# A change to a kernel

A Trainium2 kernel in Tile for eight cores. Each change is traced through the code before it is run; then its result is given, and at the end why.

## The inputs

From the reference program:

~~~python
kernel_name = 'mk_flamingo_gated_d1_seqx_r8_8b3bd0'
~~~

The reference program's inputs, by name, type and shape, before any split over the cores:

~~~text
x: bfloat16 [2, 256, 256]
ctx_512: bfloat16 [2, 512, 64]
g_xattn: bfloat16 [1]
g_ffn: bfloat16 [1]
L0_xattn_Wq: bfloat16 [256, 256]
L0_xattn_Wkv_expand: bfloat16 [512, 64]
L0_xattn_Wout: bfloat16 [256, 256]
L0_ffn_router_weight: bfloat16 [64, 256]
L0_ffn_gate_up_proj: bfloat16 [64, 256, 192]
L0_ffn_down_proj: bfloat16 [64, 96, 256]
~~~

## The kernel

This version passes the check below.

~~~python
import numpy as np
import ml_dtypes
from concourse import mybir
import concourse.bass as bass
BF = mybir.dt.bfloat16
F32 = mybir.dt.float32
F16 = mybir.dt.float16
F32R = mybir.dt.float32r
ACT = mybir.ActivationFunctionType
ALU = mybir.AluOpType
AX = mybir.AxisListType
GROUPS = [list(range(8))]
NEG = -1.0e30
def input_shard_spec():
    core = ("core_a", "core_b", "hbm")
    return {
        "x": ("core_a", ("core_b", "hbm"), None),
        "ctx_512": ("core_a", None, None),
        "L0_ffn_gate_up_proj": (core, None, None),
        "L0_ffn_down_proj": (core, None, None),
    }
SELM, THR, HM, T1 = 0, 128, 144, 148
SEL, ESEL, TRI, LOW, PERM, T2 = 0, 32, 160, 224, 288, 544
def _tables():
    p = np.arange(128)
    row = np.arange(64)
    tok = 4 * (row % 16) + row // 16
    a = np.zeros((128, T1), ml_dtypes.bfloat16)
    a[:, SELM : SELM + 128] = (p[None, :] % 32) == (p[:, None] % 32)
    thr = np.zeros((128, 2, 4), np.float32)
    for half in range(2):
        for b in range(4):
            thr[:, half, b] = 64 * b + tok[32 * half + p % 32]
    a[:, THR:HM] = thr.reshape(128, 8).view(ml_dtypes.bfloat16)
    a[:, HM:T1] = 0.25 * (((p[:, None] // 16) % 4) == np.arange(4)[None, :])
    b = np.zeros((128, T2), ml_dtypes.bfloat16)
    b[:, SEL : SEL + 32] = (p[:, None] % 32) == np.arange(32)[None, :]
    b[:, ESEL : ESEL + 128] = p[:, None] == (p // 16)[None, :]
    b[0:64, TRI : TRI + 64] = tok[:, None] <= tok[None, :]
    b[64, TRI : TRI + 64] = -128.0
    b[65, TRI : TRI + 64] = -0.5
    core = np.arange(8)
    b[:, LOW : LOW + 64] = -1.0 * (core[None, :] < core[:, None]).reshape(1, 64)
    for half in range(2):
        b[0:64, PERM + 128 * half : PERM + 128 * half + 32] = row[:, None] == tok[None, 32 * half : 32 * half + 32]
    c = np.zeros((128, 400), ml_dtypes.bfloat16)
    c[0:4, 0:128] = (p[None, :] // 32) == np.arange(4)[:, None]
    huge = np.zeros((4, 4, 68), np.float32)
    huge[:, :, 64:68] = 2.0**126 * (1 - np.eye(4))[:, None, :]
    c[0:4, 128:400] = huge.reshape(4, 272)
    return a, b, c
def kernel(tc, ins, outs):
    nc = tc.nc
    out = outs[0]
    x, ctx = ins["x"], ins["ctx_512"]
    wq, wkv, wo = ins["L0_xattn_Wq"], ins["L0_xattn_Wkv_expand"], ins["L0_xattn_Wout"]
    wr, wgu, wd = ins["L0_ffn_router_weight"], ins["L0_ffn_gate_up_proj"], ins["L0_ffn_down_proj"]
    t1, t2, t3 = _tables()
    tab1_d = nc.inline_tensor(t1, name="tab1")
    tab3_d = nc.inline_tensor(t3, name="tab3")
    tab2_d = nc.inline_tensor(t2, name="tab2")
    with (
        tc.sbuf_pool(name="sb", bufs=1) as sb,
        tc.psum_pool(name="ps", bufs=1) as ps,
        tc.manual_schedule(),
    ):
        def S(shape, dt, name):
            return sb.tile(shape, dt, name=name)
        def P(name, shape, dt, bank):
            return ps.tile(shape, dt, name=name, tag=f"bank{bank}", bufs=1)
        xh = [S([128, 8, 2, 32], BF, f"xh{h}") for h in range(2)]
        tots = S([64, 8, 1], F32, "tots")
        wv = S([8, 8, 64], BF, "wv")
        yr = S([128, 4, 9, 32], BF, "yr")
        fin = [S([128, 8, 32], BF, f"fin{t}") for t in range(4)]
        shared = [a[:] for a in xh] + [tots[:], wv[:], yr[:]] + [a[:] for a in fin]
        with tc.collective(replica_groups=GROUPS, shared_outs=shared, sems=14) as cc:
            def send(i, dst, src, **pattern):
                inc = cc.remote_dma_broadcast_einops(dst, src, remote_sem=cc.sems[i], **pattern)
                cc.wait_inc(cc.sems[i], inc, acquire=[dst])
            wm = S([128, 512], BF, "wm")
            nc.vector.memset(wm[:], 0.0)
            def warm(dst, n=1, start=False):
                for _ in range(n):
                    nc.tensor.matmul(dst, wm[:, 0:128], wm[:, 0 : dst.shape[-1]], start=start, stop=True, skip_group_check=True)
            x_s = S([64, 256], BF, "x_s")
            nc.sync.dma_start(out=x_s[:], in_=x[0, :, :])
            wq_s = S([128, 2, 256], BF, "wq_s")
            nc.scalar.dma_start(out=wq_s[:], in_=wq[:, :].rearrange("(t p) i -> p t i", p=128))
            tab1 = S([128, T1], BF, "tab1_s")
            nc.scalar.dma_start(out=tab1[:], in_=tab1_d[:, :])
            wkv_s = S([128, 4, 64], BF, "wkv_s")
            nc.sync.dma_start(out=wkv_s[:], in_=wkv[:, :].rearrange("(t p) i -> p t i", p=128))
            ctx_s = S([128, 2, 64], BF, "ctx_s")
            nc.sync.dma_start(out=ctx_s[:], in_=ctx[0, 0:256, :].rearrange("(t p) l -> p t l", p=128))
            gx_s = S([128, 2], BF, "gx_s")
            nc.sync.dma_start(out=gx_s[:, 0:1], in_=ins["g_xattn"][:].partition_broadcast(128))
            nc.sync.dma_start(out=gx_s[:, 1:2], in_=ins["g_ffn"][:].partition_broadcast(128))
            wo_s = S([128, 2, 256], BF, "wo_s")
            nc.sync.dma_start(out=wo_s[:], in_=wo[:, :].rearrange("(t p) i -> p t i", p=128))
            tab2 = S([128, T2], BF, "tab2_s")
            nc.sync.dma_start(out=tab2[:], in_=tab2_d[:, :])
            tab3 = S([128, 400], BF, "tab3_s")
            nc.sync.dma_start(out=tab3[:], in_=tab3_d[:, :])
            wr_s = S([64, 256], BF, "wr_s")
            nc.sync.dma_start(out=wr_s[:], in_=wr[:, :])
            wgu_s = S([128, 2, 2, 768], BF, "wgu_s")
            for k in range(2):
                for gu in range(2):
                    nc.sync.dma_start(
                        out=wgu_s[:, k, gu].rearrange("p (e i) -> p e i", e=8),
                        in_=wgu[:, k * 128 : (k + 1) * 128, gu * 96 : gu * 96 + 96].rearrange("e p i -> p e i"),
                    )
            wd_s = S([128, 6, 256], BF, "wd_s")
            nc.sync.dma_start(out=wd_s[:], in_=wd[:, :, :].rearrange("e i h -> (e i) h").rearrange("(p t) h -> p t h", p=128))
            ident = S([128, 128], BF, "ident")
            one = S([128, 128], BF, "one")
            nc.gpsimd.memset(one[:], 1.0)
            nc.gpsimd.affine_select(
                ident[:], one[:], [[-1, 128]], ALU.is_equal, 0.0, base=0, channel_multiplier=1
            )
            ident32 = S([32, 32], F32, "ident32")
            mhalf = S([64, 1], F32, "mhalf")
            nc.gpsimd.memset(mhalf[:], -0.5)
            st1 = S([64, 9], F32, "st1")
            st2 = [S([32, 9], F32, f"st2{X}") for X in range(2)]
            for st in [st1] + st2:
                nc.gpsimd.memset(st[:, 6:8], 0.0)
                nc.gpsimd.memset(st[:, 8:9], 256e-5)
            kio = S([128, 256], BF, "kio")
            nc.gpsimd.iota(kio[:], [[1, 256]], base=0, channel_multiplier=0, allow_small_or_imprecise_dtypes=True)
            va = S([128, 2, 4, 68], BF, "va")
            nc.gpsimd.memset(va[:, :, :, 64:68], 1.0)
            pid = nc.gpsimd.partition_id()
            nc.vector.bn_stats(st1[:, 0:6], x_s[:])
            mv1 = S([64, 2], F32, "mv1")
            nc.vector.bn_aggr(mv1[:], st1[:])
            rstd1 = S([64, 1], F32, "rstd1")
            nc.gpsimd.tensor_tensor(rstd1[:], mv1[:, 1:2], mhalf[:], ALU.pow)
            thr = S([128, 2], F32, "thr")
            nc.gpsimd.tensor_copy(
                thr[:], tab1[:, THR:HM].bitcast(F32).rearrange("p (h b) -> p h b", h=2)[:, :, bass.ds(pid % 4, 1)].rearrange("p h b -> p (h b)")
            )
            nc.gpsimd.tensor_scalar(ident32[:], ident[0:32, 0:32], -1.0, None, ALU.mult)
            m01 = S([128, 128], BF, "m01")
            nc.gpsimd.memset(m01[:], 0.0)
            nc.gpsimd.memset(m01[64:66, 0:64], 1.0)
            wt = S([128, 128], BF, "wt")
            nc.gpsimd.memset(wt[:], 0.0)
            om = [S([128, 4, 4, 16], BF, f"om{t}") for t in range(2)]
            hTr = S([128, 2, 128], F16, "hTr")
            nx = [S([128, 256], F32, f"nx{X}") for X in range(2)]
            dg = [S([128, 32], F32, f"dg{X}") for X in range(2)]
            oT = [S([128, 2, 128], BF, f"oT{X}") for X in range(2)]
            for X in range(2):
                nc.gpsimd.memset(oT[X][:], 0.0)
                nc.gpsimd.memset(dg[X][:], 0.0)
                nc.gpsimd.memset(nx[X][:], 0.0)
            nc.gpsimd.memset(hTr[:, :, 64:128], 0.0)
            low = S([64, 8], BF, "low")
            nc.gpsimd.tensor_copy(low[:], tab2[0:64, LOW : LOW + 64].rearrange("p (c r) -> p c r", c=8)[:, bass.ds(pid, 1), :].rearrange("p c r -> p (c r)"))
            mask = S([128, 2, 256], BF, "mask")
            def make_mask(half):
                nc.vector.tensor_scalar(mask[:, half, :], kio[:], thr[:, half : half + 1], NEG, ALU.is_gt, ALU.mult)
            fill = P("wm_p", [128, 512], F32, 3)[:]
            warm(fill, 6, True)
            wqT_p = [P(f"wqT_p{k}", [128, 256], BF, (5, 2)[k]) for k in range(2)]
            wkT_p = P("wkT_p", [64, 256], BF, 6)
            wvT_p = P("wvT_p", [64, 256], BF, 7)
            ctxT_p = P("ctxT_p", [64, 256], BF, 4)
            for k in range(2):
                for t in range(2):
                    nc.tensor.transpose(
                        wqT_p[k][:, t * 128 : (t + 1) * 128], wq_s[:, t, k * 128 : (k + 1) * 128], ident[:]
                    )
            for t in range(2):
                nc.tensor.transpose(wkT_p[:, t * 128 : (t + 1) * 128], wkv_s[:, t, :], ident[:])
            for t in range(2):
                nc.tensor.transpose(ctxT_p[:, t * 128 : (t + 1) * 128], ctx_s[:, t, :], ident[:])
            wkT = S([64, 256], BF, "wkT")
            wvT = S([64, 256], BF, "wvT")
            ctxT = S([64, 256], BF, "ctxT")
            wqT = [S([128, 256], BF, f"wqT{k}") for k in range(2)]
            xn = S([64, 256], BF, "xn")
            xnT = S([128, 2, 64], BF, "xnT")
            kT = [S([128, 256], BF, f"kT{t}") for t in range(2)]
            qb = [S([128, 2, 4, 32], BF, f"qb{X}") for X in range(2)]
            nc.scalar.copy(wqT[0][:], wqT_p[0][:])
            nc.vector.tensor_scalar(xn[:], x_s[:], mv1[:, 0:1], rstd1[:], ALU.subtract, ALU.mult)
            nc.scalar.copy(wkT[:], wkT_p[:])
            nc.vector.tensor_copy(wqT[1][:], wqT_p[1][:])
            xnT_p = P("xnT_p", [128, 2, 64], BF, 5)
            for k in range(2):
                nc.tensor.transpose(xnT_p[:, k, :], xn[:, k * 128 : (k + 1) * 128], ident[0:64, 0:64])
            for t in range(2):
                nc.tensor.transpose(wvT_p[:, t * 128 : (t + 1) * 128], wkv_s[:, 2 + t, :], ident[:])
            nc.scalar.copy(ctxT[:], ctxT_p[:])
            make_mask(0)
            nc.vector.tensor_copy(
                xnT[:].rearrange("p k (t j) -> p k t j", t=4), xnT_p[:].rearrange("p k (j t) -> p k t j", t=4)
            )
            make_mask(1)
            nc.scalar.copy(wvT[:], wvT_p[:])
            s_p = {}
            def add_mask(n):
                s_p[n] = P(f"s_p{n}", [128, 256], F32, n)
                rows = slice(64 * (n % 2), 64 * (n % 2) + 32)
                nc.tensor.matmul(
                    s_p[n][:], tab1[rows, SELM : SELM + 128], mask[rows, n // 4, :], start=True, stop=False, skip_group_check=True
                )
            def scores(X, i):
                rows = slice(64 * (i % 2), 64 * (i % 2) + 64)
                nc.tensor.matmul(
                    s_p[4 * X + i][:],
                    qb[X][rows, i // 2].rearrange("p a q -> p (a q)"),
                    kT[i // 2][rows, :],
                    start=False,
                    stop=True,
                    skip_group_check=True,
                )
            kT_p = [P(f"kT_p{t}", [128, 256], F32, (6, 4)[t]) for t in range(2)]
            qT_p = P("qT_p", [128, 2, 64], F32, 5)
            def keys(t):
                nc.tensor.matmul(kT_p[t][:], wkT[:, t * 128 : (t + 1) * 128], ctxT[:], start=True, stop=True)
            add_mask(0)
            add_mask(1)
            keys(0)
            for t in range(2):
                for k in range(2):
                    nc.tensor.matmul(
                        qT_p[:, t, :], wqT[k][:, t * 128 : (t + 1) * 128], xnT[:, k, :], start=(k == 0), stop=(k == 1)
                    )
            keys(1)
            v_p = P("v_p", [128, 2, 256], F32, 7)
            for kt in range(2):
                nc.tensor.matmul(v_p[:, kt, :], ctxT[:, kt * 128 : (kt + 1) * 128], wvT[:], start=True, stop=True)
            nc.scalar.copy(kT[0][:], kT_p[0][:])
            nc.scalar.copy(kT[1][:], kT_p[1][:])
            for X, t, n in ((0, 0, 1), (0, 1, 1), (1, 0, 2)):
                nc.vector.tensor_tensor(
                    qb[X][:, t : t + n],
                    qT_p[:, t : t + n, 32 * X : 32 * X + 32].unsqueeze(2).broadcast_to([128, n, 4, 32]),
                    tab1[:, HM : HM + 4].unsqueeze(1).unsqueeze(3).broadcast_to([128, n, 4, 32]),
                    ALU.mult,
                )
            tg = S([128, 2], F32, "tg")
            nc.scalar.activation(tg[:], gx_s[:], ACT.Tanh)
            nc.scalar.activation(
                va[:, :, :, 0:64], v_p[:].rearrange("p t (a c) -> p t a c", a=4), ACT.Copy, scale=tg[:, 0:1]
            )
            scores(0, 0)
            scores(0, 1)
            add_mask(2)
            add_mask(3)
            scores(0, 2)
            scores(0, 3)
            woT = S([128, 2, 256], BF, "woT")
            add_mask(4)
            add_mask(5)
            add_mask(6)
            add_mask(7)
            for i in range(4):
                scores(1, i)
            warm(s_p[7][:], 2)
            nm = [S([128, 1], F32, f"nm{n}") for n in range(8)]
            p_s = [S([128, 256], BF, f"p_s{n}") for n in range(8)]
            pT = [S([128, 2, 2, 128], BF, f"pT{n}") for n in range(4)]
            rc = [S([128, 4, 4], F32, f"rc{X}") for X in range(2)]
            y_p, o_p, pT_ps, oT_ps = {}, {}, {}, {}
            def neg_max(X, i):
                n = 4 * X + i
                nc.vector.tensor_reduce(nm[n][:], s_p[n][:], AX.X, ALU.max, negate=True)
            def exps(X, i):
                n = 4 * X + i
                nc.scalar.activation(p_s[n][:], s_p[n][:], ACT.Exp, bias=nm[n][:])
            def trans(X, m, bank):
                pT_ps[X, m] = P(f"pT_p{X}{m}", [128, 2, 2, 128], BF, bank)
                for a in range(2):
                    for kt in range(2):
                        nc.tensor.transpose(
                            pT_ps[X, m][:, a, kt, :], p_s[4 * X + 2 * m + a][:, kt * 128 : (kt + 1) * 128], ident[:]
                        )
            def trans_one(n, bank):
                p = P(f"pT_q{n}", [128, 2, 128], BF, bank)
                for kt in range(2):
                    nc.tensor.transpose(p[:, kt, :], p_s[n][:, kt * 128 : (kt + 1) * 128], ident[:])
                nc.vector.tensor_copy(pT[n // 2][:, n % 2], p[:])
            def values(X, i):
                for kt in range(2):
                    nc.tensor.matmul(
                        o_p[X][:, i, :],
                        pT[2 * X + i // 2][:, i % 2, kt, :],
                        va[:, kt, i, :],
                        start=False,
                        stop=(kt == 1),
                        skip_group_check=True,
                    )
            def clear(X, bank):
                o_p[X] = P(f"o_p{X}", [128, 4, 68], F32, bank)
                nc.tensor.matmul(
                    o_p[X][:].rearrange("p i c -> p (i c)"), tab3[:, 0:128], tab3[:, 128:400], start=True, stop=False, skip_group_check=True
                )
            def denominators(X):
                nc.vector.reciprocal(rc[X][:], o_p[X][:, :, 64:68])
            def scale_o(X):
                nc.vector.tensor_tensor(
                    om[X][:],
                    o_p[X][:, :, 0:64].rearrange("p i (a c) -> p i a c", a=4),
                    rc[X][:].unsqueeze(3).broadcast_to([128, 4, 4, 16]),
                    ALU.mult,
                )
            def project(X, bank):
                oT_ps[X] = P(f"oT_p{X}", [128, 2, 32], F32, bank)
                for t in range(2):
                    nc.tensor.matmul(
                        oT_ps[X][:, t, :],
                        om[X][:, 2 * t : 2 * t + 2].rearrange("p i a c -> p (i a c)"),
                        tab2[:, SEL : SEL + 32],
                        start=True,
                        stop=True,
                    )
            def residual(X, bank):
                y_p[X] = P(f"y_p{X}", [128, 512], F32, bank)
                nc.tensor.matmul(
                    y_p[X][:, 0:256], tab2[0:64, PERM + 128 * X : PERM + 128 * X + 128], x_s[:], start=True, stop=False
                )
            def output(X):
                for t in range(2):
                    nc.tensor.matmul(y_p[X][:, 0:256], oT[X][:, t, :], woT[:, t, :], start=False, stop=(t == 1))
            for i in range(4):
                neg_max(0, i)
                exps(0, i)
            neg_max(1, 0)
            trans(0, 0, 0)
            neg_max(1, 1)
            nc.scalar.copy(pT[0][:], pT_ps[0, 0][:])
            warm(s_p[7][:], 1)
            trans_one(2, 1)
            trans_one(3, 2)
            exps(1, 0)
            exps(1, 1)
            neg_max(1, 2)
            exps(1, 2)
            neg_max(1, 3)
            exps(1, 3)
            fill = P("fill1", [128, 512], F32, 1)[:]
            warm(fill, 1, True)
            clear(0, 3)
            for i in range(4):
                values(0, i)
            denominators(0)
            scale_o(0)
            woT_p = P("woT_p", [128, 2, 256], BF, 0)
            for t in range(2):
                for o in range(2):
                    nc.tensor.transpose(
                        woT_p[:, t, o * 128 : (o + 1) * 128], wo_s[:, o, t * 128 : (t + 1) * 128], ident[:]
                    )
            nc.scalar.copy(woT[:], woT_p[:])
            scrap = S([64, 1], F32, "scrap")
            nc.scalar.activation(scrap[:], mhalf[:], ACT.Silu)
            trans(1, 0, 4)
            residual(0, 2)
            nc.vector.tensor_copy(pT[2][:], pT_ps[1, 0][:])
            project(0, 1)
            nc.vector.tensor_copy(oT[0][:, :, 0:32], oT_ps[0][:])
            trans(1, 1, 6)
            nc.vector.tensor_copy(pT[3][:], pT_ps[1, 1][:])
            clear(1, 5)
            values(1, 0)
            values(1, 1)
            output(0)
            values(1, 2)
            values(1, 3)
            residual(1, 0)
            dummy = P("dummy", [128, 512], F32, 7)[:]
            warm(dummy, 2, True)
            mv2 = [S([32, 2], F32, f"mv2{X}") for X in range(2)]
            rstd2 = [S([32, 1], F32, f"rstd2{X}") for X in range(2)]
            hT = [S([128, 2, 32], BF, f"hT{X}") for X in range(2)]
            hT_ps = {}
            yx = [y_p[X][0:32, 0:256] for X in range(2)]
            def stats(X):
                nc.vector.bn_stats(st2[X][:, 0:6], yx[X])
            def moments(X):
                nc.vector.bn_aggr(mv2[X][:], st2[X][:])
                nc.gpsimd.tensor_tensor(rstd2[X][:], mv2[X][:, 1:2], mhalf[0:32], ALU.pow)
                nc.scalar.activation(nx[X][0:32], yx[X], ACT.Identity, bias=mv2[X][:, 0:1], scale=-1.0)
            def normal(X):
                nc.vector.tensor_scalar(dg[X][0:32], ident32[:], rstd2[X][:], None, ALU.mult)
            def turn(X, bank):
                hT_ps[X] = P(f"hT_p{X}", [128, 2, 32], F32, bank)
                for k in range(2):
                    nc.tensor.matmul(
                        hT_ps[X][:, k, :], nx[X][:, k * 128 : (k + 1) * 128].bitcast(F32R), dg[X][:].bitcast(F32R), start=True, stop=True
                    )
            def spread(X):
                def local():
                    nc.scalar.copy(hTr[:, :, 32 * X : 32 * X + 32], hT_ps[X][:])
                if X == 1:
                    local()
                nc.scalar.copy(hT[X][:], hT_ps[X][:])
                send(X, xh[X][:].rearrange("p r k c -> p r (k c)"), hT[X][:].rearrange("p k c -> p (k c)"), repeat="R p f -> S p R f")
                if X == 0:
                    local()
            def keep(X):
                x1b = S([32, 256], BF, f"x1b{X}")
                nc.scalar.copy(x1b[:], yx[X])
                send(
                    (2, 13)[X],
                    yr[:, 2 * X : 2 * X + 2, 8, :],
                    x1b[:],
                    rearrange="R (t j) (S f) -> S (R j) t f",
                    sizes={"t": 2, "f": 32},
                )
            stats(0)
            denominators(1)
            moments(0)
            scale_o(1)
            project(1, 4)
            nc.scalar.copy(oT[1][:, :, 0:32], oT_ps[1][:])
            normal(0)
            turn(0, 1)
            output(1)
            warm(dummy, 1, True)
            wrT_p = P("wrT_p", [128, 2, 64], BF, 5)
            for k in range(2):
                nc.tensor.transpose(wrT_p[:, k, :], wr_s[:, k * 128 : (k + 1) * 128], ident[0:64, 0:64])
            wrT = S([128, 2, 64], F16, "wrT")
            spread(0)
            nc.scalar.mul(wrT[:], wrT_p[:], 0.5)
            stats(1)
            moments(1)
            keep(0)
            warm(dummy, 2, True)
            wb = S([128, 512], BF, "wb")
            hrs, hs = {}, {}
            gu_ps = {}
            def gate_up(n, first=0, last=4):
                hf, i = divmod(n, 6)
                if first == 0:
                    gu_ps[n] = P(f"gu_p{n}", [128, 2, 256], F32, (1, 3, 4, 5, 6, 0)[n % 6])
                for m in range(first, last):
                    gu, k = divmod(m, 2)
                    nc.tensor.matmul(
                        gu_ps[n][:, gu, :],
                        wgu_s[:, k, gu, i::6],
                        xh[hf][:, :, k, :].rearrange("p r (t j) -> p t r j", t=2),
                        start=(k == 0),
                        stop=(k == 1),
                    )
            sgs = {}
            def gate(n):
                sgs[n] = sb.tile([128, 256], BF, name="sg", bufs=4)
                nc.scalar.activation(sgs[n][:], gu_ps[n][:, 0, :], ACT.Silu)
            ups = {}
            def gate_copy(n):
                if n % 2 == 0 or n == 1:
                    sgs[n - n % 2] = sb.tile([128, 2, 256], BF, name="sg2", bufs=3)
                    ups[n - n % 2] = sb.tile([128, 2, 256], BF, name="up2", bufs=3)
                m = n - n % 2
                nc.scalar.activation(sgs[m][:, n % 2, :], gu_ps[n][:, 0, :], ACT.Silu)
                nc.scalar.copy(ups[m][:, n % 2, :], gu_ps[n][:, 1, :])
            def hidden(n):
                if n // 2 not in hrs:
                    hrs[n // 2] = sb.tile([128, 2, 256], BF, name="hr", bufs=6)
                return hrs[n // 2]
            def mul(n):
                nc.vector.tensor_tensor(hidden(n)[:, n % 2, :], gu_ps[n][:, 1, :], sgs[n][:], ALU.mult)
            def mul1(n):
                nc.vector.tensor_tensor(hidden(n)[:, n % 2], ups[n - n % 2][:, n % 2], sgs[n - n % 2][:, n % 2], ALU.mult)
            def mul2(n, engine):
                engine.tensor_tensor(hidden(n)[:], ups[n][:], sgs[n][:], ALU.mult)
            def weigh(m, engine=nc.vector):
                hf = m // 3
                h = sb.tile([128, 2, 256], BF, name="h", bufs=6)
                engine.tensor_tensor(
                    h[:], hrs[m][:], wb[:, 256 * hf : 256 * hf + 256].unsqueeze(1).broadcast_to([128, 2, 256]), ALU.mult
                )
                hs[m] = h
            outv = out.rearrange("b s f -> (b s) f").rearrange("(p t) f -> t p f", t=4)
            def down(t, banks):
                hf, tt = divmod(t, 2)
                ys = S([128, 256], BF, f"ys{t}")
                width = 256 // len(banks)
                for a, bank in enumerate(banks):
                    yt = P(f"yt{t}{a}", [128, width], F32, bank)
                    cols = slice(a * width, a * width + width)
                    for i in (2, 3, 0, 1, 4, 5) if t > 1 else range(6):
                        nc.tensor.matmul(
                            yt[:],
                            hs[3 * hf + i // 2][:, i % 2, tt * 128 : (tt + 1) * 128],
                            wd_s[:, i, cols],
                            start=(i == (2 if t > 1 else 0)),
                            stop=(i == 5),
                        )
                    nc.scalar.copy(ys[:, cols], yt[:])
                send(5 + t, yr[:, t, 0:8, :], ys[:], rearrange="R p (S f) -> S p R f")
            def finish(t):
                zb = S([128, 32], BF, f"zb{t}")
                with nc.allow_low_precision("output dtype"):
                    nc.vector.tensor_reduce(zb[:], yr[:, t].rearrange("p r f -> p f r"), AX.X, ALU.add)
                send(9 + t, fin[t][:], zb[:], repeat="R p f -> S p R f")
                nc.sync.dma_start(out=outv[t], in_=fin[t][:].rearrange("p r f -> p (r f)"))
            gate_up(0)
            gate_up(1, 0, 2)
            normal(1)
            turn(1, 7)
            gate_up(1, 2)
            gate(0)
            spread(1)
            keep(1)
            mul(0)
            gate_up(2, 0, 2)
            lg_p = [P(f"lg_p{a}", [128, 64], F32, (7, 2)[a]) for a in range(2)]
            for a in range(2):
                for k in range(2):
                    nc.tensor.matmul(lg_p[a][:], hTr[:, k, :], wrT[:, k, :], start=(k == 0), stop=(k == 1))
            gate_up(2, 2)
            top = S([64, 8], F32, "top")
            nc.vector.max(top[:], lg_p[0][0:64])
            u = S([64, 64], F32, "u")
            nc.scalar.activation(u[:], lg_p[1][0:64], ACT.Tanh, bias=top[:, 0:1], scale=-1.0)
            lr = S([64, 64], F32, "lr")
            nc.vector.match_replace(lr[:], top[:], lg_p[0][0:64], -3.0e38)
            nc.vector.tensor_scalar(m01[0:64, 0:64], lr[:], -1.0e38, None, ALU.is_le)
            den = S([64, 64], F32, "den")
            nc.vector.tensor_scalar(den[:], u[:], 1.0, None, ALU.add)
            nc.vector.reciprocal(den[:], den[:])
            gate_up(3)
            gate_up(4, 0, 2)
            cT_p = P("cT_p", [128, 64], F32, 2)
            nc.tensor.matmul(cT_p[:], m01[:], tab2[:, TRI : TRI + 64], start=True, stop=True)
            tot = S([64, 1], F32, "tot")
            nc.vector.tensor_scalar(tot[:], cT_p[0:64, 63:64], 128.5, None, ALU.add)
            send(3, tots[:], tot[:], repeat="R p f -> S p R f")
            wun = S([64, 64], F32, "wun")
            ws = S([64, 1], F32, "ws")
            nc.vector.scalar_tensor_tensor(wun[:], den[:], -0.5, m01[0:64, 0:64], ALU.add, ALU.mult, accum_out=ws[:])
            wrc = S([64, 1], F32, "wrc")
            nc.vector.reciprocal(wrc[:], ws[:])
            nc.vector.tensor_scalar(wt[0:64, 0:64], wun[:], wrc[:], tg[0:64, 1:2], ALU.mult, ALU.mult)
            gate_copy(1)
            gate_copy(2)
            gate_copy(3)
            gate_up(4, 2)
            gate_up(5)
            mul1(1)
            mul1(2)
            gate_copy(4)
            gate_copy(5)
            gate_up(6)
            gate_up(7, 0, 2)
            wT_p = P("wT_p", [128, 128], BF, 7)
            nc.tensor.transpose(wT_p[:], wt[:], ident[:])
            gate_up(7, 2)
            off = S([64, 8], F32, "off")
            noff = S([64, 1], F32, "noff")
            nc.vector.scalar_tensor_tensor(
                off[:], tots[:].rearrange("p r c -> p (r c)"), 1.0, low[:], ALU.mult, ALU.mult, accum_out=noff[:]
            )
            wT = S([64, 64], BF, "wT")
            nc.vector.tensor_copy(wT[:], wT_p[0:64, 0:64])
            wk = S([64, 64], BF, "wk")
            nc.vector.scalar_tensor_tensor(wk[:], cT_p[0:64], noff[:], wT[:], ALU.is_le, ALU.mult)
            send(4, wv[:], wk[:], rearrange="R (S a) c -> S a R c")
            mul2(4, nc.gpsimd)
            mul1(3)
            gate(6)
            gate(7)
            mul(6)
            mul(7)
            gate_up(8)
            gate(8)
            mul(8)
            gate_up(9)
            gate(9)
            mul(9)
            gate_up(10, 0, 1)
            wb_p = P("wb_p", [128, 512], F32, 7)
            nc.tensor.matmul(
                wb_p[:],
                tab2[0:8, ESEL : ESEL + 128],
                wv[:].rearrange("a r (t j) -> a t r j", t=4),
                start=True,
                stop=True,
            )
            nc.scalar.copy(wb[:, 0:256], wb_p[:, 0:256])
            nc.scalar.copy(wb[:, 256:512], wb_p[:, 256:512])
            gate_up(10, 1)
            gate_up(11)
            weigh(0)
            weigh(1)
            weigh(2)
            weigh(3, nc.gpsimd)
            gate(10)
            gate(11)
            mul(10)
            weigh(4)
            mul(11)
            weigh(5)
            down(0, (2,))
            down(1, (7,))
            down(2, (1,))
            finish(0)
            down(3, (3, 4))
            finish(1)
            finish(2)
            finish(3)
~~~

## The check

Each version is built for the chip and then run in the instruction-level simulator with its race detector on. The run must end, and the outputs must be finite and agree with the reference within bounds. A version can fail by a data race, a semaphore race, a deadlock, NaN or inf, wrong values, a read of memory that it has not written, or a refusal by the build. The simulator fills memory that was never written with NaN and refuses most reads of bytes that still belong to an earlier tile. Tile gives a tile its slot at its first write; tiles of one tag take their slots in the order in which the code first writes them, while other ready work may be reordered; a deadlock over slots is found when the kernel is built.

## Change 1, to the kernel above

~~~diff
--- before.py
+++ after.py
@@ -87,12 +87,12 @@
             nc.sync.dma_start(out=x_s[:], in_=x[0, :, :])
             wq_s = S([128, 2, 256], BF, "wq_s")
             nc.scalar.dma_start(out=wq_s[:], in_=wq[:, :].rearrange("(t p) i -> p t i", p=128))
-            tab1 = S([128, T1], BF, "tab1_s")
-            nc.scalar.dma_start(out=tab1[:], in_=tab1_d[:, :])
+            ctx_s = S([128, 2, 64], BF, "ctx_s")
+            nc.scalar.dma_start(out=ctx_s[:], in_=ctx[0, 0:256, :].rearrange("(t p) l -> p t l", p=128))
             wkv_s = S([128, 4, 64], BF, "wkv_s")
             nc.sync.dma_start(out=wkv_s[:], in_=wkv[:, :].rearrange("(t p) i -> p t i", p=128))
-            ctx_s = S([128, 2, 64], BF, "ctx_s")
-            nc.sync.dma_start(out=ctx_s[:], in_=ctx[0, 0:256, :].rearrange("(t p) l -> p t l", p=128))
+            tab1 = S([128, T1], BF, "tab1_s")
+            nc.sync.dma_start(out=tab1[:], in_=tab1_d[:, :])
             gx_s = S([128, 2], BF, "gx_s")
             nc.sync.dma_start(out=gx_s[:, 0:1], in_=ins["g_xattn"][:].partition_broadcast(128))
             nc.sync.dma_start(out=gx_s[:, 1:2], in_=ins["g_ffn"][:].partition_broadcast(128))
@@ -163,7 +163,8 @@
             def make_mask(half):
                 nc.vector.tensor_scalar(mask[:, half, :], kio[:], thr[:, half : half + 1], NEG, ALU.is_gt, ALU.mult)
             fill = P("wm_p", [128, 512], F32, 3)[:]
-            warm(fill, 6, True)
+            warm(fill, 5, True)
+            warm(fill[:, 0:384], 1, True)
             wqT_p = [P(f"wqT_p{k}", [128, 256], BF, (5, 2)[k]) for k in range(2)]
             wkT_p = P("wkT_p", [64, 256], BF, 6)
             wvT_p = P("wvT_p", [64, 256], BF, 7)
@@ -194,13 +195,15 @@
                 nc.tensor.transpose(xnT_p[:, k, :], xn[:, k * 128 : (k + 1) * 128], ident[0:64, 0:64])
             for t in range(2):
                 nc.tensor.transpose(wvT_p[:, t * 128 : (t + 1) * 128], wkv_s[:, 2 + t, :], ident[:])
-            nc.scalar.copy(ctxT[:], ctxT_p[:])
-            make_mask(0)
+            nc.vector.tensor_copy(ctxT[:], ctxT_p[:])
             nc.vector.tensor_copy(
                 xnT[:].rearrange("p k (t j) -> p k t j", t=4), xnT_p[:].rearrange("p k (j t) -> p k t j", t=4)
             )
+            make_mask(0)
             make_mask(1)
             nc.scalar.copy(wvT[:], wvT_p[:])
+            tg = S([128, 2], F32, "tg")
+            nc.scalar.activation(tg[:], gx_s[:], ACT.Tanh)
             s_p = {}
             def add_mask(n):
                 s_p[n] = P(f"s_p{n}", [128, 256], F32, n)
@@ -222,14 +225,14 @@
             qT_p = P("qT_p", [128, 2, 64], F32, 5)
             def keys(t):
                 nc.tensor.matmul(kT_p[t][:], wkT[:, t * 128 : (t + 1) * 128], ctxT[:], start=True, stop=True)
-            add_mask(0)
-            add_mask(1)
             keys(0)
             for t in range(2):
                 for k in range(2):
                     nc.tensor.matmul(
                         qT_p[:, t, :], wqT[k][:, t * 128 : (t + 1) * 128], xnT[:, k, :], start=(k == 0), stop=(k == 1)
                     )
+            add_mask(0)
+            add_mask(1)
             keys(1)
             v_p = P("v_p", [128, 2, 256], F32, 7)
             for kt in range(2):
@@ -243,8 +246,6 @@
                     tab1[:, HM : HM + 4].unsqueeze(1).unsqueeze(3).broadcast_to([128, n, 4, 32]),
                     ALU.mult,
                 )
-            tg = S([128, 2], F32, "tg")
-            nc.scalar.activation(tg[:], gx_s[:], ACT.Tanh)
             nc.scalar.activation(
                 va[:, :, :, 0:64], v_p[:].rearrange("p t (a c) -> p t a c", a=4), ACT.Copy, scale=tg[:, 0:1]
             )
~~~

### Trace

1. The diff, hunk by hunk.
 - Loads: `ctx_s` moves to the scalar queue and `tab1` to the sync queue, with names, shapes and sources unchanged.
 - Warm-up: six 512-column matmuls in bank 3 become five of 512 and one on `fill[:, 0:384]`.
 - Copies: the `ctxT` copy goes from scalar to vector, `make_mask(0)` moves behind the `xnT` copy, and the `tg` tile and its Tanh move up behind the `wvT` copy.
 - PE: `add_mask(0)` and `add_mask(1)` move behind `keys(0)` and the four q matmuls (banks 0, 1, 6, 5).
 - The old `tg` lines go.

2. Do the swapped loads still come before their readers? `ctx_s` is first read by `nc.tensor.transpose(ctxT_p...)`; `tab1` by the gpsimd `thr` copy, then by `add_mask` and the `qb` multiply. All follow both `dma_start` lines under the same Python names. The loads are plain bf16 copies. The Trainium skill's DMA page allows a plain load from either SP or ACT, and warns that completion is not FIFO per issuing engine. No reader relies on queue order here: each read depends on its tile's write, and Tile generates that wait. Closed.

3. Is the short warm-up legal? `warm` takes `dst.shape[-1]` = 384 and reads `wm[:, 0:384]`, inside 512 and zeroed by the memset. Output is 384 fp32 = 1536 bytes, within one 2 KiB bank. Nothing reads `wm_p`. Bank 3 is next taken by `s_p3`, whose `add_mask(3)` has `start=True`, so leftover bits do not matter. Closed.

4. Can vector perform the `ctxT` copy? `ctxT_p` is `[64, 256]` BF in bank 4, written whole by two 128-column transposes. The skill's PSUM page lets VectorE read any dtype there; it is the only tensor input and the output is SBUF bf16. Each transpose has unit step and even runs, so its pairs land aligned. Bytes of `ctxT` match the scalar copy's. Bank 4's other users, `kT_p1` and `s_p4`, wait for that tile's release. Closed.

5. Does the new vector order make a cycle? Vector runs `xn`, `wqT[1]`, `ctxT`, `xnT`, mask 0, mask 1, `qb`. PE runs the wqT, wkT and ctxT transposes, then xnT, wvT, `keys(0)`, q, masks, `keys(1)`, `v_p`.
 - `ctxT` needs only transposes that precede xnT on PE.
 - `xnT` needs the xnT transposes, which need `xn` and bank 5 freed by scalar's `wqT[0]` copy, the first in this run of copies.
 - The masks need `kio` and `thr`; gpsimd's `thr` needs `tab1` and `pid`, and queues after `rstd1`, fed by the early `mv1`. None of these waits on masks or later PE work.
 Closed without a cycle.

6. Does the PE reorder block a slot?
 - `keys(0)` takes bank 6 after scalar's `wkT` copy, and needs vector's `ctxT`, earlier than the masks.
 - `qT_p` takes bank 5 after vector's `xnT` copy.
 - `add_mask(0)` and `(1)` take banks 0 and 1 for the first time, and need vector's mask 0.
 - `keys(1)` takes bank 4 after `ctxT`; `v_p` takes bank 7 after scalar's `wvT`.
 - Scalar's following work is Tanh, which needs only `gx_s`, then the `kT` copies.
 In every tag, the tile order is unchanged: bank 5 `wqT_p0, xnT_p, qT_p, s_p5`; bank 6 `wkT_p, kT_p0, s_p6`. Closed.

7. Do the moved masks harm an accumulation? `add_mask(0)` clears bits in bank 0 and `add_mask(1)` in bank 1; q groups sit in bank 5 and are finished (t=0: k=0,1; t=1: k=0,1) before them. `scores(0, 0)` and `scores(0, 1)` use `start=False` and still come after the masks. For n=2..7 nothing moved. Mask operands at rows 0:32 and 64:96 use separate banks, so row tiles never share one with each other; the neighbours `qT_p` and `kT_p1` are in banks 5 and 4. Closed.

8. Is `tg` intact? It is written from `gx_s` columns 0 and 1, both loaded earlier, and read by the `va` scale and later by `wt`. One definition remains, ahead of both. The skill's ScalarE page warns of a wrong result from a missing table set, but says a compiler pass places each load, so Tanh's earlier place costs at most a switch. Closed.

9. Forecast: nothing found. The riskiest access is vector's read of `ctxT_p` feeding `keys(0)`; it is closed by the waits that Tile generates, with its transposes already ahead on PE. Collective sends and their semaphores are untouched, so the version should pass.

Verdict before the run: it passes the check (chance of passing: 96 in 100).

### Result

The version passed the check.

## Why change 1 passed

A near version failed with a data race:

~~~text
   bass_rust.RaceCondition: Serialization hazard on a cycle of cores: each core sends the next a remote DMA, all can be in flight at once, and on each core one crossbar transpose can be in flight together with the DMA that arrives and the one it sends.
   core 0 > core 1: I-112 (complete once core 1's semaphore $255 >= 14); core 1's transpose I-124 (complete once core 1's semaphore $123 >= 16)
   core 1 > core 0: I-112 (complete once core 0's semaphore $255 >= 8); core 0's transpose I-124 (complete once core 0's semaphore $123 >= 16)
~~~

From that version to this one (the hunks that bear on the fault; one other is left out):

~~~diff
--- before.py
+++ after.py
@@ -86,15 +86,12 @@
             x_s = S([64, 256], BF, "x_s")
             nc.sync.dma_start(out=x_s[:], in_=x[0, :, :])
-            wkvT = S([64, 512], BF, "wkvT")
-            wkT = wkvT[:, 0:256]
-            wvT = wkvT[:, 256:512]
-            ctxT = S([64, 256], BF, "ctxT")
-            wqT = [S([128, 256], BF, f"wqT{k}") for k in range(2)]
-            nc.scalar.dma_start_transpose(out=wkvT[:], in_=wkv[:, :])
-            nc.scalar.dma_start_transpose(out=ctxT[:], in_=ctx[0, 0:256, :])
-            for k in range(2):
-                nc.scalar.dma_start_transpose(out=wqT[k][:], in_=wq[:, 128 * k : 128 * k + 128])
+            wq_s = S([128, 2, 256], BF, "wq_s")
+            nc.scalar.dma_start(out=wq_s[:], in_=wq[:, :].rearrange("(t p) i -> p t i", p=128))
+            ctx_s = S([128, 2, 64], BF, "ctx_s")
+            nc.scalar.dma_start(out=ctx_s[:], in_=ctx[0, 0:256, :].rearrange("(t p) l -> p t l", p=128))
+            wkv_s = S([128, 4, 64], BF, "wkv_s")
+            nc.sync.dma_start(out=wkv_s[:], in_=wkv[:, :].rearrange("(t p) i -> p t i", p=128))
             tab1 = S([128, T1], BF, "tab1_s")
-            nc.scalar.dma_start(out=tab1[:], in_=tab1_d[:, :])
+            nc.sync.dma_start(out=tab1[:], in_=tab1_d[:, :])
             gx_s = S([128, 2], BF, "gx_s")
             nc.sync.dma_start(out=gx_s[:, 0:1], in_=ins["g_xattn"][:].partition_broadcast(128))
@@ -167,18 +164,43 @@
                 nc.vector.tensor_scalar(mask[:, half, :], kio[:], thr[:, half : half + 1], NEG, ALU.is_gt, ALU.mult)
             fill = P("wm_p", [128, 512], F32, 3)[:]
-            warm(fill, 6, True)
+            warm(fill, 5, True)
+            warm(fill[:, 0:384], 1, True)
+            wqT_p = [P(f"wqT_p{k}", [128, 256], BF, (5, 2)[k]) for k in range(2)]
+            wkT_p = P("wkT_p", [64, 256], BF, 6)
+            wvT_p = P("wvT_p", [64, 256], BF, 7)
+            ctxT_p = P("ctxT_p", [64, 256], BF, 4)
+            for k in range(2):
+                for t in range(2):
+                    nc.tensor.transpose(
+                        wqT_p[k][:, t * 128 : (t + 1) * 128], wq_s[:, t, k * 128 : (k + 1) * 128], ident[:]
+                    )
+            for t in range(2):
+                nc.tensor.transpose(wkT_p[:, t * 128 : (t + 1) * 128], wkv_s[:, t, :], ident[:])
+            for t in range(2):
+                nc.tensor.transpose(ctxT_p[:, t * 128 : (t + 1) * 128], ctx_s[:, t, :], ident[:])
+            wkT = S([64, 256], BF, "wkT")
+            wvT = S([64, 256], BF, "wvT")
+            ctxT = S([64, 256], BF, "ctxT")
+            wqT = [S([128, 256], BF, f"wqT{k}") for k in range(2)]
             xn = S([64, 256], BF, "xn")
             xnT = S([128, 2, 64], BF, "xnT")
             kT = [S([128, 256], BF, f"kT{t}") for t in range(2)]
             qb = [S([128, 2, 4, 32], BF, f"qb{X}") for X in range(2)]
+            nc.scalar.copy(wqT[0][:], wqT_p[0][:])
             nc.vector.tensor_scalar(xn[:], x_s[:], mv1[:, 0:1], rstd1[:], ALU.subtract, ALU.mult)
+            nc.scalar.copy(wkT[:], wkT_p[:])
+            nc.vector.tensor_copy(wqT[1][:], wqT_p[1][:])
             xnT_p = P("xnT_p", [128, 2, 64], BF, 5)
             for k in range(2):
                 nc.tensor.transpose(xnT_p[:, k, :], xn[:, k * 128 : (k + 1) * 128], ident[0:64, 0:64])
-            make_mask(0)
+            for t in range(2):
+                nc.tensor.transpose(wvT_p[:, t * 128 : (t + 1) * 128], wkv_s[:, 2 + t, :], ident[:])
+            nc.vector.tensor_copy(ctxT[:], ctxT_p[:])
             nc.vector.tensor_copy(
                 xnT[:].rearrange("p k (t j) -> p k t j", t=4), xnT_p[:].rearrange("p k (j t) -> p k t j", t=4)
             )
+            make_mask(0)
             make_mask(1)
+            nc.scalar.copy(wvT[:], wvT_p[:])
             tg = S([128, 2], F32, "tg")
             nc.scalar.activation(tg[:], gx_s[:], ACT.Tanh)
~~~

The rule comes from the message and matches the Trainium skill's hang page: a crossbar transpose in flight on each core of a cycle, together with the remote write that arrives and the one it sends, can hang DMA on trn2. The message reports this as a race.

The near version filled `wkvT`, `ctxT` and both `wqT` tiles with four `nc.scalar.dma_start_transpose` calls. Its report pairs transpose I-124 with remote DMA I-112 between core 0 and core 1, in both directions. The message does not say which source line is I-112. The xh sends need attention results built from those transposes, so I-112 is likely some earlier collective traffic.

This version has no DMA transpose. `nc.scalar.dma_start(out=ctx_s[:], ...)` and its fellows are plain copies, and `nc.tensor.transpose(ctxT_p[...], ctx_s[:, t, :], ident[:])` turns the data on the PE into PSUM. The condition has no crossbar member left, whatever remote traffic is in flight.

The other risk is order. `ctxT` now comes from vector, ahead of `xnT` and both masks; its PE transposes stand before those of xnT, and `keys(0)` follows. Every bank keeps its tile order, and the moved copies and masks wait only on work written before them, so no slot cycle forms.

The trace in hindsight. The forecast was right. Steps 5 and 6 decided it: the moved copies and masks wait only on earlier work. Step 4 is false in "Bank 4's other users, kT_p1 and s_p4": bank 4 also holds `pT_p10`, `oT_p1`, `gu_p2`, `gu_p8` and `yt31`. They come later, so its conclusion stands. Step 6's lists are likewise cut short: bank 5 later holds `o_p1`, `wrT_p`, `gu_p3` and `gu_p9`, and bank 6 `pT_p11`, `gu_p4` and `gu_p10`, though their order is indeed unchanged. Plain loads are what keeps the near version's hazard out, though the trace never weighed crossbar transposes against remote DMAs. The pass settles the simulator's doubts over slots and values. Steps 4 to 6 rest partly on Tile generating the waits, as the language describes; no run on a chip is shown.

To carry over. When loads are reworked in a kernel that sends between cores, check whether any load is a crossbar DMA transpose that can be in flight with remote writes arriving and leaving. A plain load turned on the PE is outside that rule, and then the slot order of its PSUM banks is the thing to check.
